# A change to a kernel

A Trainium2 kernel in raw Bass. Each change is traced through the code before it is run; then its result is given, and at the end why.

## The inputs

From the reference program:

~~~python
kernel_name = 'mk_flamingo_gated_d1_seqx_r4_d9c9ec'
~~~

The reference program's inputs, by name, type and shape:

~~~text
x: float32 [4, 512, 512]
ctx_1024: float32 [4, 512, 256]
g_xattn: float32 [1]
g_ffn: float32 [1]
L0_xattn_Wq: float32 [128, 256]
L0_xattn_bq: float32 [128]
L0_xattn_Wk: float32 [128, 256]
L0_xattn_bk: float32 [128]
L0_ffn_Wr: float32 [64, 512]
L0_ffn_router_bias: float32 [64]
L0_ffn_affinity: float32 [64, 4]
L0_ffn_te_W1: float32 [256, 512]
L0_ffn_te_b1: float32 [256]
L0_ffn_te_W2: float32 [4, 256]
L0_ffn_te_b2: float32 [4]
L0_ffn_Wg: float32 [64, 512, 128]
L0_ffn_Wu: float32 [64, 512, 128]
L0_ffn_Wd: float32 [64, 128, 512]
L0_ffn_Sg: float32 [2, 512, 512]
L0_ffn_Su: float32 [2, 512, 512]
L0_ffn_Sd: float32 [2, 512, 512]
~~~

## The kernel

This version passes the check below. Parts that the changes do not touch are left out, as marked.

~~~python
import numpy as np
import concourse.bass as bass
from concourse import mybir
from contextlib import ExitStack
B, T, D, C, DK = 4, 512, 512, 256, 128
E, F, KTOP, ND, NSH = 64, 128, 4, 4, 2
NT = B * T // 128
GMIN, GMAX = 16, 24
RANKS = B * T
RESULTS = KTOP * B * T
PAR = {}
def _layout():
    at = 0
    for name, w in (("wq", 256), ("wk", 256), ("bqk", 2), ("g", 2), ("ident", 128), ("rb", 64), ("wr", 256),
                    ("te1", 1024), ("tb1", 2), ("te2", 8), ("tb2", 4), ("aff", 256), ("iota", 64),
                    ("eoff", 64), ("half", 128), ("tri", 128), ("one", 128),
                    ("spill", 128), ("tile", 3), ("sum2", 64), ("sum4", 1), ("quad", 1)):
        PAR[name] = (at, at + w)
        at += w
    return at
PARW = _layout()
PAR0, PAR1 = PAR["wk"][1], PAR["ident"][1]
EVERY = 1
UNITS = [(0, 0, 3, 1), (1, 0, 3, 1), (1, 1, 2, 1), (3, 1, 2, 1)]
DISPATCH = (4, 12, 3)
PER_BATCH = 24
NYG = 5
STATIC_UNITS, TAIL_UNITS = 31, 16
RT, RP, CH, DW, TD = 20, 4, 22, 15, 9
LN_ORDER = [(1, 0), (1, 1), (2, 0), (1, 2), (2, 1), (1, 3), (2, 2), (2, 3)]
LN_STEPS = [5 if kind == 1 else 4 for kind, b in LN_ORDER]
class Sems:
    def __init__(self, nc, ctx):
        self.nc, self.ctx, self.all = nc, ctx, {}
    def __call__(self, name):
        if name not in self.all:
            self.all[name] = self.ctx.enter_context(self.nc.semaphore(name))
        return self.all[name]
class Chain:
    def __init__(self, e, sem, at=0):
        self.e, self.sem, self.n = e, sem, at
    def after(self, n=None):
        self.e.wait_ge(self.sem, self.n if n is None else n)
    def step(self, ins):
        ins.then_inc(self.sem, 1)
        self.n += 1
        return self.n
def shared_unit(u):
    b, r = divmod(u, PER_BATCH)
    if r < 16:
        return ("up" if r % 2 else "gate"), b, r // 2
    return ("rest" if r % 2 else "first"), b, (r - 16) // 2
def shared_group(kind, b, i):
    return 20 * b + (2 * i + (kind == "up") if kind in ("gate", "up") else 16 + i)
def first_part_banks():
    turn, done = [], [0]
    def take(name, b, n):
        turn.extend((name, b, i) for i in range(n))
    def unit(n):
        for u in range(done[0], done[0] + n):
            kind, b, i = shared_unit(u)
            if kind == "rest":
                assert len(turn) - turn.index(("first", b, i)) <= 8
            else:
                turn.append((kind, b, i))
        done[0] += n
    def qk(b):
        take("q", b, 1)
        take("k", b, 1)
    qk(0)
    qk(1)
    take("en", 0, 4)
    take("en", 1, 4)
    take("trA", 0, 4)
    take("skip", 1, 4)
    for b in range(B):
        if b:
            take("lg", b - 1, 1)
        take("xm", b, 4)
        if b + 2 < B:
            qk(b + 2)
        unit(UNITS[b][0])
        if b:
            take("pos", b - 1, 1)
        take("tr2", b, 4)
        if b + 2 < B:
            take("en", b + 2, 4)
        unit(UNITS[b][1])
        take("h1", b, 1)
        take("lgT", b, 1)
        unit(1)
        take("h2", b, 1)
        unit(UNITS[b][2] - 1)
        take("l2", b, 1)
        unit(UNITS[b][3])
    take("lg", B - 1, 1)
    unit(DISPATCH[0])
    take("pos", B - 1, 1)
    take("cnt", 0, 1)
    unit(DISPATCH[1])
    take("tab", 0, 1)
    unit(DISPATCH[2])
    return turn, {g: n for n, g in enumerate(turn)}
FIRST_UNITS = sum(sum(u) for u in UNITS) + sum(DISPATCH)
MIDDLE_UNITS = STATIC_UNITS + len(range(GMIN, GMAX + 1, EVERY))
assert FIRST_UNITS + MIDDLE_UNITS + TAIL_UNITS == PER_BATCH * B
def later_banks(place):
    order = [u for u in map(shared_unit, range(FIRST_UNITS, PER_BATCH * B)) if u[0] != "rest"]
    edge = order.index(shared_unit(FIRST_UNITS + MIDDLE_UNITS))
    where, last = {}, {}
    for n, g in enumerate(order):
        k = n % 2 if n < edge else (n - edge) % 8
        where[g] = (k, last.get(k), n >= edge)
        last[k] = g
    return where
def build(nc, x, xT_in, ctxT, par, wsh, wgu, wd, tok, out):
    fp32, i32 = mybir.dt.float32, mybir.dt.int32
    u32, bf16 = mybir.dt.uint32, mybir.dt.bfloat16
    ALU, ACT, AX = mybir.AluOpType, mybir.ActivationFunctionType, mybir.AxisListType
    ctx = ExitStack()
    with ctx:
        S = Sems(nc, ctx)
        def sb(name, shape, dt=fp32):
            return ctx.enter_context(nc.sbuf_tensor(name, shape, dt))
        P_ = sb("par_sb", [128, PARW])
        def p(name, a=0, b=None):
            lo, hi = PAR[name]
            return P_[:, lo + a:(hi if b is None else lo + b)]
        acc = sb("acc", [128, NT, D])
        xTm = sb("xTm", [128, B - 1, 4, T])
        hsm = sb("hsm", [128, 8, 512])
        shw = sb("shw", [128, NSH, 3, 4, 512])
        ar = sb("ar", [128, 17536])
        small = sb("small", [128, 96])
        info = sb("info", [128, 8], i32)
        rows_s = sb("rows_s", [128, 128], i32)
        rows_g = sb("rows_g", [128, 128], i32)
        tokid = sb("tokid", [128, KTOP, NT], i32)
        empty = rows_s
        rows_q = p("wq").bitcast(i32).rearrange("p (j n) -> p j n", j=4)
        def cut(t, a, shape):
            n = int(np.prod(shape))
            v = t[:, a:a + n]
            if len(shape) == 2:
                v = v.rearrange("p (a b) -> p a b", a=shape[0])
            return v
        xr = cut(ar, 0, [4, 512])
        cx = [cut(ar, 2048 + 1024 * i, [2, 512]) for i in range(2)]
        qks = [cut(ar, 4096, [2, 512]), cut(ar, 13312, [2, 512])]
        Am = [cut(ar, 5120 + 2048 * i, [4, 512]) for i in range(2)]
        AT = cut(ar, 9216, [4, 512])
        xn = [cut(ar, 11264 + 2048 * i, [4, 512]) for i in range(2)]
        lg, lb, ex, tmp = (cut(ar, 15360 + 256 * i, [4, E]) for i in range(4))
        Msum = ar[:, 16384:16896].bitcast(bf16).rearrange("p (a b) -> p a b", a=NT)
        Run = ar[:, 16896:17408].bitcast(bf16).rearrange("p (a b) -> p a b", a=NT)
        tri_one = ar[:, 17408:17536].bitcast(bf16)
        tri, one = tri_one[:, 0:128], tri_one[:, 128:256]
        lt = sb("lt", [128, 512])
        h1s = p("tri", 0, 256)
        xT = [xTm[:, b % 3, :, :] for b in range(B)]
        hs = [hsm[:, n, :] for n in range(8)]
        cnt = cut(ar, 15360, [6, E])
        cni = cnt[:, 4:6, :].bitcast(i32)
        two, tw2, over, rowt = (cut(ar, 15744 + 128 * i, [2, E]) for i in range(4))
        tc = cut(ar, 16256, [16, 2])
# ... lines 166 to 177 left out
        bank = [ctx.enter_context(nc.psum_tensor(f"bank{i}", [128, 512], fp32)) for i in range(8)]
        xnd = nc.dram_tensor("xnd", (NT * 128, D), fp32)
        tabd = nc.dram_tensor("tabd", (E * RANKS + 256, 1), i32)
        xnq = xnd.ap().rearrange("n (q d) -> (n q) d", q=4)
        yd = nc.dram_tensor("yd", (RESULTS + GMAX * 512, D), fp32)
# ... lines 183 to 208 left out
        def result_bank(t):
            return bank[(2, 3, 6, 7)[t % 4]]
        def whole(g):
            return 4 if g == 0 else 2 if g < GMIN else 3
        def nth_whole(g, i=0):
            return sum(map(whole, range(g))) + i
        def nth_spread(g, i=0):
            return 4 * g - nth_whole(g) + i - whole(g)
        def gathered(g, i):
            return sum(16 if i < whole(h) else 64 for h in range(g + 1))
        def bc(ap, shape):
            return ap.to_broadcast(shape)
        turn, place = first_part_banks()
        def bank_of(name, b, i=0):
            return bank[place[name, b, i] % 8]
        last_on = {n % 8: g for n, g in enumerate(turn)}
        later = later_banks(place)
        def shared_bank(kind, b, i):
            key = ("first" if kind == "rest" else kind, b, i)
            return bank_of(*key) if key in place else bank[later[key][0]]
        def ln_count(kind, b):
            return LN_ORDER.index((kind, b))
        def ln_end(n):
            return sum(LN_STEPS[:n + 1])
        def own_units(do):
            at = [0]
            def unit(n=1):
                for _ in range(n):
                    if at[0] < PER_BATCH * B:
                        do(*shared_unit(at[0]))
                        at[0] += 1
            return unit
        def group_units(g):
            return (g + 1) * STATIC_UNITS // GMIN - g * STATIC_UNITS // GMIN
        def end_units(j):
            return (j + 1) * TAIL_UNITS // NT - j * TAIL_UNITS // NT
        def tile_program(e, unit, work, last=None):
            for g in range(GMIN):
# ... lines 247 to 260 left out
        def sync_program(e):
            def load_x(b):
                e.dma_start(acc[:, 4 * b:4 * b + 4, :],
                            x[b].rearrange("(c p) d -> p c d", p=128)).then_inc(S(f"d_x{b}"), 16)
            def load_cx(b):
                if b >= 2:
                    e.wait_ge(S("qk"), 2 * (b - 2) + 2)
                for k in range(2):
                    e.dma_start(cx[b % 2][:, k, :], ctxT[b, :, k, :]).then_inc(S(f"d_cx{b % 2}{k}"), 16)
            def load_xr(b):
                if b:
                    e.wait_ge(S("xm"), 4 * b)
                e.dma_start(xr, xT_in[b]).then_inc(S("d_xr"), 16)
            def spread_A(b):
                z = b % 2
                e.wait_ge(S("at"), 2 * b + 2)
                e.wait_ge(S("ata"), 2 * b + 2)
                if b == 1:
                    e.wait_ge(S("trA"), 4)
                else:
                    e.wait_ge(S(f"d_sa{b - 1}"), 256)
                for q in range(4):
                    for j in range(4):
                        e.dma_start(Am[1 - z][32 * q:32 * q + 32, :, 128 * j:128 * j + 128],
                                    Am[z][32 * j:32 * j + 32, :, 128 * q:128 * q + 128]).then_inc(S(f"d_sa{b}"), 16)
# ... lines 286 to 314 left out
            def experts(t):
                reason = "the dispatch takes the minimum with the last expert"
                def pair(a, high):
                    return nc.values_load_multi_w_load_instructions(
                        info[t:t + 1, a:a + 2], engines=[mybir.EngineType.SP], min_val=0, max_val=high,
                        skip_runtime_bounds_check_because=reason)[1]
                return zip(pair(0, E - 1), pair(2, 1))
            def load_up(t):
                m, z = t // 2 % 2, t % 2
                if t >= 4:
                    e.wait_ge(S("eG"), t - 3)
                for c, (w, load) in enumerate(experts(t)):
                    e.dma_start(wup[4 * m + 2 * z + c], wgu[bass.ds(w, 1), :, :].rearrange("o p n -> (o p) n"),
                                cond=load).then_inc(S(f"d_wu{2 * m + z}"), 16)
            def load_down(t):
                m, z = t // 2 % 2, t % 2
                if t >= 4:
                    e.wait_ge(S("eY"), t - 3)
                for c, (w, load) in enumerate(experts(t)):
                    e.dma_start(wdn[4 * m + 2 * z + c], wd[bass.ds(w, 1), :, :].rearrange("o p n -> (o p) n"),
                                cond=load).then_inc(S(f"d_wd{2 * m + z}"), 16)
            e.wait_ge(S("xm"), 16)
            e.wait_ge(S("info"), 1)
            def work(g):
                for t in range(4 * g, 4 * g + 4):
                    load_up(t)
                if g == 1:
                    e.wait_ge(S("sh"), 36)
                if g:
                    last(g)
            def last(g):
                for t in range(4 * g - 4, 4 * g):
                    load_down(t)
            tile_program(e, lambda n=1: None, work, last)
            def load_results(j):
                if j >= NYG:
                    e.wait_ge(S("comb"), 4 * (j - NYG + 1))
                e.dma_start(yg[j % NYG], yd.ap()[512 * j:512 * j + 512, :].rearrange("(p k) d -> p k d", k=KTOP)
                            ).then_inc(S(f"d_yg{j % NYG}"), 16)
# ... lines 354 to 363 left out
        def pool_program(e):
# ... lines 365 to 367 left out
            def norm(kind, b):
                n = ln_count(kind, b)
                h = (n + 1) % 2
                m, s, r, nb = mv[:, h], rs[:, h, 0, :], rs[:, h, 1, :], rs[:, h, 2, :]
                e.wait_ge(S("ag"), 4 * n + 4)
                sd.step(e.tensor_scalar(s, m[:, :, 1], 1e-5, None, ALU.add))
                if n == 0:
                    e.wait_ge(S("mh"), 1)
                sd.after()
                sd.step(e.tensor_tensor(r, s, mhalf[:, :], ALU.pow))
                sd.after()
                if kind == 1:
                    q = slice(4 * b, 4 * b + 4)
                    if b == 0:
                        e.wait_ge(S("tanh"), 1)
                    sd.step(e.tensor_scalar(s1[:, q], r, tg1, None, ALU.mult))
                    sd.after()
                    sd.step(e.tensor_tensor(nb, m[:, :, 0], s1[:, q], ALU.mult))
                    sd.after()
                    sd.step(e.tensor_scalar(c1[:, q], nb, -1.0, None, ALU.mult))
                else:
                    sd.step(e.tensor_tensor(nb, m[:, :, 0], r, ALU.mult))
                    sd.after()
                    sd.step(e.tensor_scalar(nb, nb, -1.0, None, ALU.mult))
                assert sd.n == ln_end(n)
            def running(b):
                e.wait_ge(S("rt"), RT * (b + 1))
                for c in range(4):
                    j = 4 * b + c
                    if j == 0:
                        rp.step(e.memset(Run[:, 0, :], 0.0))
                    else:
                        rp.after()
                        rp.step(e.tensor_tensor(Run[:, j, :], Run[:, j - 1, :], Msum[:, j - 1, :], ALU.add))
            def scatter(b, first, last):
                if b == 0 and first == 0:
                    e.wait_ge(S("d_tab0"), 32)
                    e.wait_ge(S("d_tok"), 16)
                for k in range(first, last):
                    e.wait_ge(S("addr"), 4 * b + k + 1)
                    for c in range(4):
                        j = 4 * b + c
                        e.indirect_dma_start(tabd.ap()[:, :],
                                             bass.IndirectOffsetOnAxis(ap=sloti[:, k, j:j + 1], axis=0),
                                             tokid[:, k, j:j + 1], None).then_inc(S(f"d_sc{b}"), 16)
            def gather(t):
                g, i = divmod(t, 4)
                if g and i < whole(g - 1):
                    e.wait_ge(S("eT"), nth_whole(g - 1, i) + 1)
                elif g:
                    e.wait_ge(S("eV"), nth_spread(g - 1, i) + 1)
                if i < whole(g):
# ... lines 420 to 428 left out
            def store(t):
                e.wait_ge(S("eE"), t + 1)
                e.indirect_dma_start(yd.ap()[:, :], bass.IndirectOffsetOnAxis(ap=rows_s[:, t:t + 1], axis=0),
                                     ysb[t % 4], None).then_inc(S(f"d_y{t % 4}"), 16)
# ... lines 433 to 459 left out
            def gathers(g):
                for t in range(4 * g, 4 * g + 4):
                    gather(t)
            def stores(g):
                for t in range(4 * g, 4 * g + 4):
                    store(t)
            def work(g):
                if g + 1 < GMIN:
                    gathers(g + 1)
                elif g + 1 < GMAX:
                    n = e.value_load(info[0:1, 4:5], min_val=GMIN, max_val=GMAX)
                    with e.If(n > g + 1):
                        gathers(g + 1)
                if g:
                    stores(g - 1)
            def last(g):
                stores(g - 1)
                for t in range(4 * g - 4, 4 * g):
                    e.wait_ge(S(f"d_y{t % 4}"), 16 * g)
            tile_program(e, lambda n=1: None, work, last)
            e.nop().then_inc(S("yall"), 1)
        def scalar_program(e):
# ... lines 482 to 484 left out
            e.activation(small[:, 0:2], p("g"), ACT.Tanh).then_inc(S("tanh"), 1)
            def qk(b):
                e.wait_ge(S("qk"), 2 * b + 1)
                qs, ks = qks[b == 1][:, 0, :], qks[b == 1][:, 1, :]
                if b >= 2:
                    e.wait_ge(S("en"), 4 if b == 2 else 4 * b)
                e.activation(qs, bank_of("q", b)[:, :], ACT.Identity, bias=p("bqk", 0, 1)).then_inc(S("qs"), 1)
                e.wait_ge(S("qk"), 2 * b + 2)
                e.activation(ks, bank_of("k", b)[:, :], ACT.Identity, bias=p("bqk", 1, 2)).then_inc(S("ks"), 1)
            def energy(b):
                z = b % 2
                for m in range(4):
# ... lines 497 to 499 left out
                    if b:
                        e.wait_ge(S("ri"), 4 * (b - 1) + m + 1)
                    e.activation(Am[z][:, m, :], bank_of("en", b, m)[:, :], ACT.Exp, bias=nmx[:, m:m + 1],
                                 accum_out=sm[:, m:m + 1]).then_inc(S("exp"), 1)
                    if m % 2:
                        e.wait_ge(S("ri"), 4 * b + m + 1)
                        e.activation(Am[z][:, m, :], Am[z][:, m, :], ACT.Copy,
                                     scale=ri[:, m:m + 1]).then_inc(S("ata"), 1)
            def norm(kind, b):
                n = ln_count(kind, b)
                h = (n + 1) % 2
                r, nb = rs[:, h, 1, :], rs[:, h, 2, :]
                e.wait_ge(S("sd"), ln_end(n))
                if kind == 1:
                    for c in range(4):
                        a = acc[:, 4 * b + c, :]
                        e.activation(a, a, ACT.Identity,
                                     bias=c1[:, 4 * b + c:4 * b + c + 1]).then_inc(S("n1a"), 1)
                    return
                if b >= 2:
                    e.wait_ge(S("tr2"), 4 * (b - 2) + 4)
                    e.wait_ge(S(f"d_xn{b - 2}"), 16)
                e.wait_ge(S("x1"), 4 * b + 4)
                for c in range(2, 4):
                    e.activation(xn[b % 2][:, c, :], acc[:, 4 * b + c, :], ACT.Identity, bias=nb[:, c:c + 1],
                                 scale=r[:, c:c + 1]).then_inc(S("n2a"), 1)
            def turn_A(b):
                for n in range(4):
                    e.wait_ge(S("trA"), 4 * b + n + 1)
                    e.activation(AT[:, n, :], bank_of("trA", b, n)[:, :], ACT.Copy).then_inc(S("AT"), 1)
            def second_turn(b):
                for c in range(4):
                    e.wait_ge(S("tr2"), 4 * b + c + 1)
                    if c == 0 and b == B - 1:
                        e.wait_ge(S("sh"), 16)
                    e.activation(xT[b][:, :, 128 * c:128 * c + 128],
                                 bank_of("tr2", b, c)[:, :].rearrange("p (k t) -> p k t", k=4),
                                 ACT.Copy).then_inc(S("xT"), 1)
            def task_parts(b):
                e.wait_ge(S("h1"), b + 1)
                if b:
                    e.wait_ge(S("h2"), b)
                else:
                    e.wait_ge(S("tri"), 1)
                e.activation(h1s, bank_of("h1", b)[:, 0:256], ACT.Copy).then_inc(S("h1s"), 1)
            def logits(b):
                e.wait_ge(S("lgT"), b + 1)
                if b:
                    e.wait_ge(S("lg"), b)
                e.activation(lt[:, :], bank_of("lgT", b)[:, :], ACT.Copy).then_inc(S("lt"), 1)
            def task_hidden(b):
                e.wait_ge(S("h2"), b + 1)
                if b == 0:
                    e.wait_ge(S("d_par2"), 16)
                for j in range(2):
                    e.activation(small[:, 20 + 2 * b + j:21 + 2 * b + j], bank_of("h2", b)[:, j:j + 1], ACT.Gelu,
                                 bias=p("tb1", j, j + 1)).then_inc(S("gelu"), 1)
            def task_dist(b):
                e.wait_ge(S("td"), TD * b + 3)
                r = row[:, b, :]
                e.activation(r[:, 4:8], r[:, 0:4], ACT.Exp, bias=r[:, 9:10],
                             accum_out=r[:, 10:11]).then_inc(S("tde"), 1)
            def router(b):
                e.wait_ge(S("rt"), RT * b + 4)
                if b:
                    e.wait_ge(S("ch"), CH * b)
                e.activation(ex, tmp[:, :, :], ACT.Exp).then_inc(S("rexp"), 1)
            def shared(kind, b, i):
                if kind != "gate":
                    return
                g = shared_group(kind, b, i)
                e.wait_ge(S("sh"), g + 1)
                if b:
                    e.wait_ge(S("sh"), 20 * b)
                e.activation(hs[i], shared_bank(kind, b, i)[:, :], ACT.Silu).then_inc(S("silu"), 1)
            unit = own_units(shared)
            qk(0)
            qk(1)
            energy(0)
            turn_A(0)
            norm(1, 0)
            energy(1)
            norm(1, 1)
            for b in range(B):
                if b:
                    router(b - 1)
                norm(2, b)
                if b + 2 < B:
                    qk(b + 2)
                unit(UNITS[b][0])
                second_turn(b)
                if b + 2 < B:
                    assert UNITS[b][1] == 0
                    task_parts(b)
                    logits(b)
                    energy(b + 2)
                else:
                    unit(UNITS[b][1])
                    task_parts(b)
                    logits(b)
                unit(1)
                task_hidden(b)
                unit(UNITS[b][2] - 1)
                task_dist(b)
                if b + 2 < B:
                    norm(1, b + 2)
                unit(UNITS[b][3])
            router(3)
            unit(sum(DISPATCH))
            def turned(t):
                g, i = divmod(t, 4)
                e.wait_ge(S("eT"), nth_whole(g, i) + 1)
                if g:
                    e.wait_ge(S("eG"), t - 3)
                e.activation(xgT[i], bank[2 + i % 2][:, :].rearrange("p (k t) -> p k t", k=4),
                             ACT.Copy).then_inc(S("eX"), 1)
            def gated(t):
                e.wait_ge(S("eG"), t + 1)
                if t >= 2:
                    e.wait_ge(S("eH"), t - 1)
                e.activation(sg[t % 2], bank[4 + t % 2][:, 0:128], ACT.Silu).then_inc(S("eS"), 1)
            def work(g):
                for i in range(whole(g)):
                    turned(4 * g + i)
                for t in range(4 * g, 4 * g + 4):
                    gated(t)
            tile_program(e, unit, work)
            e.activation(small[:, 80:81], small[:, 0:1], ACT.Copy).then_inc(S("endA"), 1)
            for j in range(NT):
                unit(end_units(j))
        def vector_program(e):
            e.memset(empty[:, :], RESULTS).then_inc(S("zero"), 1)
            def norm(kind, b):
                n = ln_count(kind, b)
                h = (n + 1) % 2
                m, r = mv[:, h], rs[:, h, 1, :]
                if n >= 2:
                    k0, b0 = LN_ORDER[n - 2]
                    if k0 == 1:
                        e.wait_ge(S("sd"), ln_end(n - 2))
                    else:
                        e.wait_ge(S("n2a"), 2 * b0 + 2)
                        e.wait_ge(S("n2d"), 2 * b0 + 2)
                for c in range(4):
                    if kind == 1:
                        if c == 0:
                            e.wait_ge(S(f"d_x{b}"), 16)
                    else:
                        e.wait_ge(S("x1"), 4 * b + c + 1)
                    if n:
                        e.wait_ge(S("ag"), 4 * (n - 1) + c + 1)
                    e.bn_stats(stats[:, c, :], acc[:, 4 * b + c, :]).then_inc(S("bn"), 1)
                    e.wait_ge(S("bn"), 4 * n + c + 1)
                    e.bn_aggr(m[:, c, :], stats[:, c, :]).then_inc(S("ag"), 1)
                if kind == 2:
                    e.wait_ge(S("sd"), ln_end(n) - 2)
                    if b >= 2:
                        e.wait_ge(S("tr2"), 4 * (b - 2) + 4)
                        e.wait_ge(S(f"d_xn{b - 2}"), 16)
                    for c in range(2):
                        e.tensor_scalar(xn[b % 2][:, c, :], acc[:, 4 * b + c, :], m[:, c, 0:1], r[:, c:c + 1],
                                        ALU.subtract, ALU.mult).then_inc(S("n2d"), 1)
            def energy(b):
                z = b % 2
                def highest(m):
                    e.wait_ge(S("en"), 4 * b + m + 1)
                    if b:
                        e.wait_ge(S("nmx"), 4 * (b - 1) + m + 1)
                    e.reduce_max(mx[:, m:m + 1], bank_of("en", b, m)[:, :], AX.X).then_inc(S("mx"), 1)
                    e.wait_ge(S("mx"), 4 * b + m + 1)
                    if b:
                        e.wait_ge(S("exp"), 4 * (b - 1) + m + 1)
                    e.tensor_scalar(nmx[:, m:m + 1], mx[:, m:m + 1], -1.0, None, ALU.mult).then_inc(S("nmx"), 1)
                highest(0)
                for m in range(4):
                    if m < 3:
                        highest(m + 1)
                    e.wait_ge(S("exp"), 4 * b + m + 1)
                    if b:
                        if m % 2:
# ... lines 680 to 687 left out
            def turn_A(b):
                e.wait_ge(S(f"d_sa{b}"), 256)
                e.wait_ge(S("xm"), 4 * b)
                for m in range(4):
                    e.transpose(AT[:, :, 128 * m:128 * m + 128].rearrange("p k (j s) -> p k j s", j=4),
                                Am[1 - b % 2][:, m, :].rearrange("p (j k f) -> p k j f", j=4, k=4)
                                ).then_inc(S("AT"), 1)
            def mixed(b):
                for c in range(4):
                    a = acc[:, 4 * b + c, :]
                    e.wait_ge(S("xm"), 4 * b + c + 1)
                    e.wait_ge(S("n1a"), 4 * b + c + 1)
                    e.scalar_tensor_tensor(a, bank_of("xm", b, c)[:, :], s1[:, 4 * b + c:4 * b + c + 1], a, ALU.mult,
                                           ALU.add).then_inc(S("x1"), 1)
            def second_turn(b):
                xm = small[:, 4 + 4 * b:8 + 4 * b]
                for c in range(4):
                    e.wait_ge(S("xT"), 4 * b + c + 1)
                    if b and c == 0:
                        e.wait_ge(S("xms"), 6 * b)
                    e.tensor_reduce(xp[:, c, :], xT[b][:, :, 128 * c:128 * c + 128], AX.X, ALU.add).then_inc(S("xms"), 1)
                e.wait_ge(S("xms"), 6 * b + 4)
                e.tensor_reduce(xm, xp[:, :, :].rearrange("p c k -> p k c"), AX.X, ALU.add).then_inc(S("xms"), 1)
                e.wait_ge(S("xms"), 6 * b + 5)
                e.tensor_scalar(xm, xm, 1.0 / T, None, ALU.mult).then_inc(S("xms"), 1)
            td = Chain(e, S("td"))
            def task_dist(b):
# ... lines 715 to 728 left out
                for n in range(1, 4):
                    td.after()
                    td.step(e.scalar_tensor_tensor(d, aff[0:1, n, :], r[:, 12 + n:13 + n], d, ALU.mult, ALU.add))
            rt = Chain(e, S("rt"))
            ch = Chain(e, S("ch"))
            def router(b):
                pb = bank_of("lg", b)
                iota = bc(p("iota").unsqueeze(1), [128, 4, E])
                def index(k):
                    return bc(i8f[:, 4 * b:4 * b + 4, k:k + 1], [128, 4, E])
                e.wait_ge(S("lg"), b + 1)
                if b:
                    ch.after()
                rt.step(e.tensor_copy(lg[:, :, :], pb[:, 0:256].rearrange("p (c e) -> p c e", c=4)))
                rt.after()
                t0 = rt.step(e.tensor_tensor(lb[:, :, :], lg[:, :, :], bc(p("rb").unsqueeze(1), [128, 4, E]), ALU.add))
                rt.step(e.tensor_reduce(rmx[:, :], lg[:, :, :], AX.X, ALU.max))
                rt.after()
                if b:
                    e.wait_ge(S("rexp"), b)
                rt.step(e.tensor_tensor(tmp[:, :, :], lg[:, :, :], bc(rmx[:, :].unsqueeze(2), [128, 4, E]),
                                        ALU.subtract))
                for c in range(4):
                    rt.after(t0)
                    rt.step(e.max(v8[:, c, :], lb[:, c, :]))
                    rt.after()
                    rt.step(e.max_index(i8[:, c, :], v8[:, c, :], lb[:, c, :]))
                rt.after()
                rt.step(e.tensor_copy(i8f[:, 4 * b:4 * b + 4, :], i8[:, :, :]))
                M = Msum[:, 4 * b:4 * b + 4, :]
                for k in range(4):
                    rt.after()
                    rt.step(e.tensor_tensor(M if k == 0 else lg, iota, index(k), ALU.is_equal))
                    if k:
                        rt.after()
                        rt.step(e.tensor_tensor(M, M, lg, ALU.add))
                assert rt.n == RT * (b + 1)
            def ranked(b):
                e.wait_ge(S("pos"), b + 1)
                rt.after()
                ch.step(e.tensor_tensor(lb, bank_of("pos", b)[:, 0:256].rearrange("p (c e) -> p c e", c=4),
                                        bc(p("eoff").unsqueeze(1), [128, 4, E]), ALU.add))
            def chosen(b, first, last):
                if first == 0:
                    e.wait_ge(S("rexp"), b + 1)
                    ch.step(e.tensor_reduce(Zs[:, 4 * b:4 * b + 4], ex, AX.X, ALU.add))
                for k in range(first, last):
                    q = slice(4 * b, 4 * b + 4)
                    ch.after()
                    ch.step(e.tensor_tensor(lg, bc(p("iota").unsqueeze(1), [128, 4, E]),
                                            bc(i8f[:, 4 * b:4 * b + 4, k:k + 1], [128, 4, E]), ALU.is_equal))
                    ch.after()
                    ch.step(e.tensor_tensor(tmp, lg, lb, ALU.mult))
                    ch.after()
                    ch.step(e.tensor_reduce(slot[:, k, q], tmp, AX.X, ALU.add))
                    ch.after()
                    e.tensor_copy(sloti[:, k, q], slot[:, k, q]).then_inc(S("addr"), 1)
                    ch.step(e.tensor_tensor(tmp, lg, ex, ALU.mult))
                    ch.after()
                    ch.step(e.tensor_reduce(Es[:, k, q], tmp, AX.X, ALU.add))
                assert ch.n == CH * b + 2 + 5 * last
            def shared(kind, b, i):
                if kind == "up":
# ... lines 792 to 795 left out
                if kind == "rest":
# ... lines 797 to 799 left out
                    if b < 3:
                        e.wait_ge(S("x1"), 4 * b + i + 1)
                    elif i < 3:
                        e.wait_ge(S("comb"), 4 * done[0])
                    else:
# ... lines 805 to 810 left out
            def dispatch():
                def t(i):
                    return tc[:, i, :]
                def one_of(i, n=0):
                    return tc[:, i, n:n + 1]
                def wide(ap):
                    return bc(ap.unsqueeze(2), [128, 2, E])
                def along(ap):
                    return bc(ap.unsqueeze(1), [128, 2, E])
                m8, jt, j0 = (p("tile", i, i + 1) for i in range(3))
                ti = tc.bitcast(i32)
                pc = bank_of("cnt", 0)
                e.wait_ge(S("cnt"), 1)
                ch.after()
                dp.step(e.tensor_scalar(cni[:, 0, :], pc[:, 0:64], 63.0, None, ALU.add))
                dp.after()
                dp.step(e.tensor_scalar(cni[:, 1, :], cni[:, 0, :], 6, None, ALU.arith_shift_right))
                dp.after()
                dp.step(e.tensor_scalar(cnt[:, 0, :], cni[:, 1, :], 0.0, None, ALU.max))
                src, step = 0, 1
                while step < 64:
                    dst = 1 if src != 1 else 2
                    dp.after()
                    dp.step(e.tensor_copy(cnt[:, dst, 0:step], cnt[:, src, 0:step]))
                    dp.step(e.tensor_tensor(cnt[:, dst, step:64], cnt[:, src, step:64], cnt[:, src, 0:64 - step],
                                            ALU.add))
                    src, step = dst, 2 * step
                incl, halves = cnt[:, src, :], cnt[:, 0, :]
                unit(2)
                dp.after()
# ... lines 841 to 893 left out
            def weighting():
                dp.after()
                ch.after()
                dw.step(e.reciprocal(wz[:, 0, :], Zs[:, :]))
                for k in range(4):
# ... lines 899 to 921 left out
            for b in range(B):
# ... lines 923 to 926 left out
                if b + 1 < B:
                    turn_A(b + 1)
                unit(UNITS[b][0])
                if b:
                    ranked(b - 1)
                second_turn(b)
                if b + 2 < B:
                    energy(b + 2)
                unit(UNITS[b][1])
                if b:
                    chosen(b - 1, 0, 2)
                unit(UNITS[b][2])
                task_dist(b)
                if b + 2 < B:
                    norm(1, b + 2)
                if b:
                    chosen(b - 1, 2, 4)
                unit(UNITS[b][3])
            router(3)
            unit(DISPATCH[0])
            ranked(3)
            chosen(3, 0, 4)
            unit(3)
            dispatch()
            unit(DISPATCH[1] - 5)
            row_tables()
            unit(DISPATCH[2])
            def spread(t):
                g, i = divmod(t, 4)
                e.wait_ge(S(f"d_g{i}"), gathered(g, i))
                if g:
                    e.wait_ge(S("eG"), t - 3)
                e.transpose(xgT[i].rearrange("p k (j s) -> p k j s", j=4),
                            xg[i].rearrange("p (j f k) -> p k j f", j=4, k=4)).then_inc(S("eV"), 1)
            def hidden_turned(g):
                e.wait_ge(S("eHT"), g + 1)
                if g:
                    e.wait_ge(S("eY"), 4 * g)
                e.tensor_copy(hT, bank[5][:, :]).then_inc(S("eHX"), 1)
            def hidden(t):
                e.wait_ge(S("eS"), t + 1)
                if t >= 4:
                    e.wait_ge(S("eHT"), t // 4)
                e.tensor_tensor(hh[t % 4], sg[t % 2], bank[4 + t % 2][:, 128:256], ALU.mult).then_inc(S("eH"), 1)
            def lowered(t):
                e.wait_ge(S("eY"), t + 1)
                if t >= 4:
                    e.wait_ge(S(f"d_y{t % 4}"), 16 * (t // 4))
                e.tensor_copy(ysb[t % 4], result_bank(t)[:, :]).then_inc(S("eE"), 1)
            def work(g):
                for i in range(whole(g), 4):
                    spread(4 * g + i)
                if g:
                    hidden_turned(g - 1)
                for t in range(4 * g, 4 * g + 4):
                    hidden(t)
                if g:
                    for t in range(4 * g - 4, 4 * g):
                        lowered(t)
                if g == 2:
                    weighting()
            def last(g):
                hidden_turned(g - 1)
                for t in range(4 * g - 4, 4 * g):
                    lowered(t)
            tile_program(e, unit, work, last)
            e.tensor_copy(small[:, 81:82], small[:, 0:1]).then_inc(S("endV"), 1)
            for j in range(NT):
                e.wait_ge(S(f"d_yg{j % NYG}"), 16 * (j // NYG + 1))
                for k in range(4):
                    f = 4 * j + k
                    a = acc[:, j, :]
                    if k:
                        e.wait_ge(S("comb"), f)
                    elif j < 15:
                        e.wait_ge(S("shacc"), j + 1)
                    e.scalar_tensor_tensor(a, yg[j % NYG][:, k, :], wts[:, k, j:j + 1], a, ALU.mult,
                                           ALU.add).then_inc(S("comb"), 1)
                done[0] = j + 1
                unit(end_units(j))
        def tensor_program(e):
            def emptied(name, b, i):
                return {"q": ("qs", b + 1), "k": ("ks", b + 1), "en": ("exp", 4 * b + i + 1),
                        "trA": ("AT", 4 * b + i + 1), "xm": ("x1", 4 * b + i + 1),
                        "tr2": ("xT", 4 * b + i + 1), "h1": ("h1s", b + 1), "lgT": ("lt", b + 1),
                        "h2": ("gelu", 2 * b + 2), "l2": ("td", TD * b + 1),
                        "lg": ("rt", RT * b + 1), "skip": ("exp", 4 * b + i + 1), "cnt": ("dp", 1), "pos": ("ch", CH * b + 1),
                        "tab": ("tabs", 3),
                        "gate": ("silu", 8 * b + i + 1), "up": ("hs", 8 * b + i + 1),
                        "first": ("shacc", 4 * b + i + 1)}[name]
            def take(name, b, i=0):
                n = place[name, b, i]
                if n >= 8:
                    sem, v = emptied(*turn[n - 8])
                    e.wait_ge(S(sem), v)
                return bank_of(name, b, i)
            def take_over(k):
                sem, v = emptied(*last_on[k])
                e.wait_ge(S(sem), v)
            def qk(b):
                z = b % 2
                if b == 0:
                    e.wait_ge(S("d_par0"), 16)
                pq, pk = take("q", b), take("k", b)
                e.wait_ge(S(f"d_cx{z}0"), 16 * (b // 2 + 1))
                e.matmul(pq[:, :], p("wq", 0, 128), cx[z][:, 0, :], start=True, stop=False)
                e.matmul(pk[:, :], p("wk", 0, 128), cx[z][:, 0, :], start=True, stop=False)
                e.wait_ge(S(f"d_cx{z}1"), 16 * (b // 2 + 1))
                e.matmul(pq[:, :], p("wq", 128, 256), cx[z][:, 1, :], start=False, stop=True).then_inc(S("qk"), 1)
                e.matmul(pk[:, :], p("wk", 128, 256), cx[z][:, 1, :], start=False, stop=True).then_inc(S("qk"), 1)
            def energy(b):
                qs, ks = qks[b == 1][:, 0, :], qks[b == 1][:, 1, :]
                e.wait_ge(S("qs"), b + 1)
                e.wait_ge(S("ks"), b + 1)
                for m in range(4):
                    pb = take("en", b, m)
                    e.matmul(pb[:, :], qs[:, 128 * m:128 * m + 128], ks, start=True, stop=True).then_inc(S("en"), 1)
            def four(pb, ins, sem):
                for c in range(4):
                    t = e.transpose(pb[:, 128 * c:128 * c + 128], ins[c], p("ident"))
                t.then_inc(S(sem), 1)
            def turn_A(b):
                z = b % 2
                e.wait_ge(S("d_par"), 16)
                e.wait_ge(S("at"), 2 * b + 2)
                e.wait_ge(S("ata"), 2 * b + 2)
                for n in range(4):
                    four(take("trA", b, n), [Am[z][:, m, 128 * n:128 * n + 128] for m in range(4)], "trA")
            def mixed(b):
                e.wait_ge(S("d_xr"), 16 * (b + 1))
                e.wait_ge(S("AT"), 4 * b + 4)
                for c in range(4):
                    pb = take("xm", b, c)
                    for n in range(4):
                        t = e.matmul(pb[:, :], xr[:, n, 128 * c:128 * c + 128], AT[:, n, :], start=n == 0,
                                     stop=n == 3)
                    t.then_inc(S("xm"), 1)
            def second_turn(b):
                z = b % 2
                for c in range(4):
                    if c < 2:
                        e.wait_ge(S("n2d"), 2 * b + c + 1)
                    else:
                        e.wait_ge(S("n2a"), 2 * b + c - 1)
                    four(take("tr2", b, c), [xn[z][:, c, k:512:4] for k in range(4)], "tr2")
            def task_hidden(b):
                e.wait_ge(S("xms"), 6 * b + 6)
                if b == 0:
                    e.wait_ge(S("d_par2"), 16)
                pb = take("h1", b)
                for k in range(4):
                    t = e.matmul(pb[32 * k:32 * k + 32, 0:256], bc(small[:, 4 + 4 * b + k:5 + 4 * b + k], [128, 32]),
                                 te1[:, k, :], start=True, stop=True)
                t.then_inc(S("h1"), 1)
            def logits(b):
                w0 = PAR["wr"][0]
                e.wait_ge(S("xT"), 4 * b + 4)
                pb = take("lgT", b)
                for n in range(2):
                    for h in range(2):
                        k = 2 * h + n
                        t = e.matmul(pb[64 * h:64 * h + 64, :], P_[:, w0 + 64 * k:w0 + 64 * k + 64], xT[b][:, k, :],
                                     start=n == 0, stop=n == 1)
                t.then_inc(S("lgT"), 1)
            def task_sums(b):
                e.wait_ge(S("h1s"), b + 1)
                pb = take("h2", b)
                for j in range(2):
                    t = e.matmul(pb[:, j:j + 1], h1s[:, 128 * j:128 * j + 128], p("sum4"), start=True, stop=True)
                t.then_inc(S("h2"), 1)
            def task_dist(b):
                e.wait_ge(S("gelu"), 2 * b + 2)
                pb = take("l2", b)
                for j in range(2):
                    t = e.matmul(pb[0:1, 0:4], small[:, 20 + 2 * b + j:21 + 2 * b + j], te2[:, j, :], start=j == 0,
                                 stop=j == 1)
                t.then_inc(S("l2"), 1)
            def router(b):
                e.wait_ge(S("lt"), b + 1)
                e.wait_ge(S("td"), TD * b + 9)
                pb = take("lg", b)
                e.matmul(pb[:, 0:256], p("half")[0:1, :], bc(row[:, b, 16:80].unsqueeze(1), [1, 4, E]), start=True,
                         stop=False)
                for c in range(4):
                    t = e.matmul(pb[:, 64 * c:64 * c + 64], lt[:, 128 * c:128 * c + 128], p("sum2"), start=False,
                                 stop=c == 3)
                t.then_inc(S("lg"), 1)
            def shared(kind, b, i):
                pb = shared_bank(kind, b, i)
                if (kind, b, i) in place:
                    take(kind, b, i)
                elif kind != "rest":
                    k, old, at_end = later[kind, b, i]
                    if old:
                        sem, v = emptied(*old)
                        e.wait_ge(S(sem), v)
                    elif at_end:
                        e.wait_ge(S("endA"), 1)
                        e.wait_ge(S("endV"), 1)
                    else:
                        take_over(k)
                if kind in ("gate", "up"):
                    s, c = divmod(i, 4)
                    e.wait_ge(S("xT"), 4 * b + 4)
                    e.wait_ge(S(f"d_sh{s}"), 16)
                    for k in range(4):
                        t = e.matmul(pb[:, :], shw[:, s, int(kind == "up"), k, 128 * c:128 * c + 128], xT[b][:, k, :],
                                     start=k == 0, stop=k == 3)
                    t.then_inc(S("sh"), 1)
                else:
                    e.wait_ge(S("hs"), 8 * b + (4 if kind == "first" else 8))
                    for n in (range(4) if kind == "first" else range(4, 8)):
                        t = e.matmul(pb[:, :], hs[n][:, 128 * i:128 * i + 128], shw[:, n // 4, 2, n % 4, :],
                                     start=n == 0, stop=n == 7)
                    if kind == "rest":
                        t.then_inc(S("sh"), 1)
            unit = own_units(shared)
            def ranks(b):
                e.wait_ge(S("tri"), 1)
                e.wait_ge(S("rt"), RT * (b + 1))
                e.wait_ge(S("rp"), RP * (b + 1))
                pb = take("pos", b)
                q = slice(4 * b, 4 * b + 4)
                e.matmul(pb[:, 0:256], tri, Msum[:, q, :], start=True, stop=False)
                e.matmul(pb[:, 0:256], one, Run[:, q, :], start=False, stop=True).then_inc(S("pos"), 1)
            def counts():
                pc = take("cnt", 0)
                e.matmul(pc[:, 0:64], one, Run[:, NT - 1, :], start=True, stop=False)
                e.matmul(pc[:, 0:64], one, Msum[:, NT - 1, :], start=False, stop=True).then_inc(S("cnt"), 1)
            def row_tables():
                e.wait_ge(S("rowt"), 2)
                pb = take("tab", 0)
                slots = two.rearrange("p a b -> p (a b)")
                e.transpose(pb[:, 0:128], slots, p("ident"))
                late = p("ident").rearrange("p (g i) -> p g i", i=4)[:, :, 2:4]
                for j in range(4):
                    t = e.matmul(pb[:, 128 + 64 * j:192 + 64 * j].rearrange("p (g i) -> p g i", i=2),
                                 slots4[:, j, :, :].rearrange("p q s -> p (q s)"), late,
                                 start=True, stop=True)
                t.then_inc(S("tabT"), 1)
            qk(0)
            qk(1)
            energy(0)
            energy(1)
            turn_A(0)
            for b in range(B):
                if b:
                    router(b - 1)
                mixed(b)
                if b + 2 < B:
                    qk(b + 2)
                unit(UNITS[b][0])
                if b:
                    ranks(b - 1)
                second_turn(b)
                if b + 2 < B:
                    energy(b + 2)
                unit(UNITS[b][1])
                task_hidden(b)
                logits(b)
                unit(1)
                task_sums(b)
                unit(UNITS[b][2] - 1)
                task_dist(b)
                unit(UNITS[b][3])
            router(3)
            unit(DISPATCH[0])
            ranks(3)
            counts()
            unit(DISPATCH[1])
            row_tables()
            unit(DISPATCH[2])
            def turn_tile(t):
                g, i = divmod(t, 4)
                e.wait_ge(S(f"d_g{i}"), gathered(g, i))
                if i >= 2:
                    e.wait_ge(S("eX"), nth_whole(g, i - 2) + 1)
                elif g:
                    e.wait_ge(S("eX"), nth_whole(g))
                else:
                    take_over(2 + i)
                if g >= 2 and i < 2:
                    e.wait_ge(S("eE"), t - 7)
                four(bank[2 + i % 2], [xg[i][:, k:512:4] for k in range(4)], "eT")
            def up_tile(t):
                g, i = divmod(t, 4)
                xx, pb = xgT[i], bank[4 + t % 2]
                e.wait_ge(S(f"d_wu{i}"), 32 * (g + 1))
                if i < whole(g):
                    e.wait_ge(S("eX"), nth_whole(g, i) + 1)
                else:
                    e.wait_ge(S("eV"), nth_spread(g, i) + 1)
                if t >= 2:
                    e.wait_ge(S("eH"), t - 1)
                else:
                    take_over(4 + t)
                if g and i == 1:
                    e.wait_ge(S("eHX"), g)
                for k in range(4):
                    for c in range(2):
                        m = e.matmul(pb[64 * c:64 * c + 64, 0:256], xx[:, k, 64 * c:64 * c + 64],
                                     wup[2 * i + c][:, 256 * k:256 * k + 256], start=k == 0, stop=k == 3)
                m.then_inc(S("eG"), 1)
            def turn_hidden(g):
                e.wait_ge(S("eH"), 4 * g + 4)
                four(bank[5], hh, "eHT")
            def down_tile(t):
                g, i = divmod(t, 4)
                e.wait_ge(S(f"d_wd{i}"), 32 * (g + 1))
                e.wait_ge(S("eHX"), g + 1)
                if i >= 2 and g:
                    e.wait_ge(S("eE"), t - 3)
                elif i >= 2:
                    take_over(4 + i)
                for c in range(2):
                    m = e.matmul(result_bank(t)[64 * c:64 * c + 64, :], hT[:, 128 * i + 64 * c:128 * i + 64 * c + 64],
                                 wdn[2 * i + c], start=True, stop=True)
                m.then_inc(S("eY"), 1)
            def down(g, turns):
                e.wait_ge(S("eX"), turns)
                for t in range(4 * g, 4 * g + 4):
                    down_tile(t)
            def work(g):
                t = 4 * g
                turn_tile(t)
                turn_tile(t + 1)
                if g:
                    turn_hidden(g - 1)
                for i in range(2, whole(g)):
                    turn_tile(t + i)
                for i in range(4):
                    up_tile(t + i)
                if g:
                    down(g - 1, nth_whole(g + 1))
            def last(g):
                turn_hidden(g - 1)
                down(g - 1, nth_whole(g))
# ... lines 1264 to 1268 left out
        def _(e):
            sync_program(e)
        @block.gpsimd
        def _(e):
            pool_program(e)
        @block.scalar
        def _(e):
            scalar_program(e)
        @block.vector
        def _(e):
            vector_program(e)
        @block.tensor
        def _(e):
            tensor_program(e)
def kernel(**inputs):
# ... lines 1284 to 1288 left out
    def put(name, v):
        lo, hi = PAR[name]
        par[:, lo:hi] = np.broadcast_to(v, (128, hi - lo))
    def rows(m, k):
        return m.reshape(k, 128, -1).transpose(1, 0, 2).reshape(128, -1)
# ... lines 1294 to 1311 left out
    put("sum2", np.tile(np.eye(64, dtype=f), (2, 1)))
# ... lines 1313 to 1331 left out
    args = [nc.dram_tensor(n, v.shape, mybir.dt.from_np(v.dtype), kind="ExternalInput").ap()
            for n, v in arrays.items()]
    o = nc.dram_tensor("out_0", (B, T, D), mybir.dt.float32, kind="ExternalOutput").ap()
# ... lines 1335 to 1338 left out
~~~

## The check

Each version is built for the chip and then run in the instruction-level simulator with its race detector on. The run must end, and the outputs must be finite and agree with the reference within bounds. A version can fail by a data race, a semaphore race, a deadlock, NaN or inf, wrong values, a read of memory that it has not written, or a refusal by the build. The simulator fills memory that was never written with NaN and refuses most reads of bytes that still belong to an earlier tile. The race detector takes semaphore waits and drains, with what follows from them, as order. Queue order serves between TensorE's matmuls and transposes, except in the row-tile case below; on another engine it does not order a compute instruction's write after an earlier compute instruction's read, whatever the distance. It also counts as data races, when nothing orders them, two engines on one PSUM bank and 32-partition quadrant, reads included; two matmuls from different row tiles of one tiling mode into one bank and quadrant; and two Pool instructions in which different Q7 cores both read or both write the same 16 partitions, the cores being counted from each operand's start partition. A wait on an engine's compute instruction covers its earlier compute instructions. Most reads of SBUF or PSUM bytes last written under another tensor's name are refused, padding included.

## Change 1, to the kernel above

~~~diff
--- before.py
+++ after.py
@@ -21,11 +21,11 @@
 PARW = _layout()
 PAR0, PAR1 = PAR["wk"][1], PAR["ident"][1]
 EVERY = 1
-UNITS = [(0, 0, 3, 1), (1, 0, 3, 1), (1, 1, 2, 1), (3, 1, 2, 1)]
+UNITS = [(0, 0, 3, 1), (2, 0, 3, 1), (2, 1, 2, 1), (3, 1, 2, 1)]
 DISPATCH = (4, 12, 3)
 PER_BATCH = 24
 NYG = 5
-STATIC_UNITS, TAIL_UNITS = 31, 16
+STATIC_UNITS, TAIL_UNITS = 29, 16
 RT, RP, CH, DW, TD = 20, 4, 22, 15, 9
 LN_ORDER = [(1, 0), (1, 1), (2, 0), (1, 2), (2, 1), (1, 3), (2, 2), (2, 3)]
 LN_STEPS = [5 if kind == 1 else 4 for kind, b in LN_ORDER]
@@ -77,8 +77,9 @@
         if b:
             take("lg", b - 1, 1)
         take("xm", b, 4)
-        if b + 2 < B:
-            qk(b + 2)
+        if b == 0:
+            qk(2)
+            qk(3)
         unit(UNITS[b][0])
         if b:
             take("pos", b - 1, 1)
@@ -584,10 +585,12 @@
                 if b:
                     router(b - 1)
                 norm(2, b)
-                if b + 2 < B:
-                    qk(b + 2)
+                if b == 0:
+                    qk(2)
                 unit(UNITS[b][0])
                 second_turn(b)
+                if b == 0:
+                    qk(3)
                 if b + 2 < B:
                     assert UNITS[b][1] == 0
                     task_parts(b)
@@ -1173,8 +1176,9 @@
                 if b:
                     router(b - 1)
                 mixed(b)
-                if b + 2 < B:
-                    qk(b + 2)
+                if b == 0:
+                    qk(2)
+                    qk(3)
                 unit(UNITS[b][0])
                 if b:
                     ranks(b - 1)
~~~

### Trace

1. The diff, hunk by hunk.
- Hunk 1: `UNITS` becomes `[(0,0,3,1),(2,0,3,1),(2,1,2,1),(3,1,2,1)]` and `STATIC_UNITS` goes from 31 to 29. It moves shared units over PSUM banks and over the semaphores `sh`, `silu`, `hs`, `shacc`.
- Hunk 2: `first_part_banks` takes q2, k2, q3 and k3 all at b = 0, which renumbers the bank turns.
- Hunk 3: the scalar program runs `qk(2)` before `second_turn(0)` and `qk(3)` after it. This touches `qks`, `qs`, `ks`, and the waits on `qk` and `en`.
- Hunk 4: the tensor program runs `qk(2)` and `qk(3)` after `mixed(0)`. This touches `cx`, two more banks, and `qk`.

2. Unit totals. UNITS now sums to 4 + 6 + 6 + 7 = 23, and DISPATCH adds 19, so `FIRST_UNITS` = 42. `MIDDLE_UNITS` = 29 + 9 = 38 and the tail is 16. The sum is 96 = 24 * 4, so the module assertion holds. The edge lies at 80, where it lay before (40 + 40).

3. Does `assert len(turn) - turn.index(("first", b, i)) <= 8` hold? Units done after b = 0, 1, 2 are 4, 10, 16. At b = 3, `unit(3)` does units 16, 17, 18: first0, rest0, first1. Then pos(2) and four tr2(3) are taken, and unit 19 is rest1, at distance 6. Unit 20 is first2, then h2, then unit 21 is rest2, at distance 2. Unit 22 is first3, then lg(3), then unit 23 is rest3, at distance 2. Unit 40 is first0 of batch 1 and unit 41 its rest, both in the last group of three. All are at most 8. The scalar `assert UNITS[b][1] == 0` holds for b = 0 and 1. The build assertions that are printed do not stop the kernel.

4. Does xT[3] replace xT[0] too soon? Scalar `second_turn(3)` waits `sh` >= 16. The tensor queue has issued units 0 to 15 by the end of b = 2, so those increments come without any help from b = 3. Closed by `if c == 0 and b == B - 1: e.wait_ge(S("sh"), 16)`.

5. The new turn list, by index:
- 0 to 3: q0, k0, q1, k1
- 4 to 7: en(0,0..3)
- 8 to 11: en(1,0..3)
- 12 to 15: trA(0,0..3)
- 16 to 19: skip(1,0..3)
- 20 to 23: xm(0,0..3)
- 24 to 27: q2, k2, q3, k3
- 28 to 31: tr2(0,0..3), since `unit(0)` adds nothing
- 32 to 35: en(2,0..3)
- 36, 37: h1(0), lgT(0)

6. Are the banks of q3 and k3 free when written? q3 is turn 26, bank 2, and `take` waits for turn[18] = skip(1,2), that is `exp` >= 4 + 2 + 1 = 7. The last user of bank 2 is en(1,2) at turn 10, which scalar `energy(1)` empties with its seventh `exp`. k3 is turn 27, bank 3, and waits `exp` >= 8 in the same way. Scalar runs `energy(1)` before `norm(2, 0)`, so both waits can be met.

7. The inputs of tensor `qk(3)`. z = 1, so it waits `d_cx10` and `d_cx11` >= 32. `load_cx(3)` waits `qk` >= 4, which qk(0) and qk(1) supply, before it overwrites cx[1]. Where the sync program calls `load_cx(3)` is left out, so its place relative to other sync waits is not judged. If the load arrives, tensor `qk(3)` raises `qk` to 8.

8. The destination of scalar `qk(3)`. `qks[b == 1]` picks qks[0] for b = 2 and again for b = 3. The result of `qk(2)` therefore lies in the same buffer until tensor `energy(2)` has read it. Is it overwritten early? The line `e.wait_ge(S("en"), 4 if b == 2 else 4 * b)` demands `en` >= 12 for b = 3. `en` reaches 4 with energy(0), 8 with energy(1), and 12 only when the fourth matmul of energy(2) finishes. The wait keeps the data intact and creates no race, but scalar now depends on all of energy(2).

9. Does tensor `energy(2)` need anything from scalar `qk(3)`? Its `qs` >= 3 and `ks` >= 3 at the head are met by scalar `qk(2)`. Its banks, through `take("en", 2, m)`:
- m = 0, turn 32: waits turn[24] = q2, `qs` >= 3. Met.
- m = 1, turn 33: waits turn[25] = k2, `ks` >= 3. Met.
- m = 2, turn 34: waits turn[26] = q3, for which `emptied` gives `("qs", b + 1)` = `qs` >= 4.
- m = 3, turn 35: waits turn[27] = k3, `ks` >= 4.

The fourth `qs` is posted only by the first activation of scalar `qk(3)`. That activation follows the wait for `en` >= 12. With m = 2 blocked, `en` stands at 10.

10. The cycle: TensorE waits at en(2,2) for `qs` >= 4, ScalarE waits in `qk(3)` for `en` >= 12, and `en` 11 and 12 come only from the blocked TensorE stream. Could another engine post either semaphore? Every printed increment of `en` is in tensor `energy` and every printed increment of `qs` is in scalar `qk`. In `energy(2)` the left-out lines of scalar `energy` (497 to 499) come after `qk(3)` on that queue and could not run. The wait for `en` also stands ahead of the q activation in program order, so the increment cannot slip in front of it.

11. Comparison with the passing order. There only q2 and k2 were taken at b = 0, so en(2,0..3) were turns 30 to 33 and waited for xm(0,2), xm(0,3), q2 and k2. None of these depends on `en` >= 12. Scalar `qk(3)` came at b = 1, after energy(2) had been issued on tensor. The cycle is new.

12. Is the stuck point reached? tr2(0,c) takes turns 28 to 31 and waits for xm(0,c), `x1` >= c + 1, from vector `mixed(0)`. Scalar `second_turn(0)` waits `tr2` 1 to 4, which tensor posts before energy(2). Nothing printed prevents both engines from arriving at the cycle. An earlier stop behind the hidden place of `load_cx(3)` would also be a hang.

13. Weighing. The build assertions hold, the early bank reuse is ordered by `exp`, and the reuse of qks[0] is guarded. The circular wait between `qs` >= 4 and `en` >= 12 depends on no timing and is met on every schedule, long before outputs exist. The forecast is a deadlock in batch 0's part of the program.

Verdict before the run: it deadlocks (chance of passing: 2 in 100).

### Result

The version deadlocked.

~~~text
DeadlockException: Deadlock detected!
simulate(): machine quiescent with 27 timeline(s) still parked — deadlock:
  core 0 I-100: parked on SemWait { wait: SyncWait { sync_type: semaphore, id: 110, ant_name: Some("at"), wait_mode: sem_ge_imm, wait_value: Some(6), wait_reg: None }, receive_overhead_ns: 0 }
  core 0 I-10567: parked on SemWait { wait: SyncWait { sync_type: semaphore, id: 180, ant_name: Some("exp"), wait_mode: sem_ge_imm, wait_value: Some(9), wait_reg: None }, receive_overhead_ns: 11 }
  core 0 I-12765: parked on SemWait { wait: SyncWait { sync_type: semaphore, id: 177, ant_name: Some("qs"), wait_mode: sem_ge_imm, wait_value: Some(4), wait_reg: None }, receive_overhead_ns: 29 }
  core 0 I-7760: parked on SemWait { wait: SyncWait { sync_type: semaphore, id: 153, ant_name: Some("ag"), wait_mode: sem_ge_imm, wait_value: Some(16), wait_reg: None }, receive_overhead_ns: 35 }
[cut]
~~~

## Trying a fix

Steps 9 and 10 found it: the parked `qs` 4 is TensorE at en(2,2), bank 2 holding q3. ScalarE's `en` 12 wait is in the cut part; `exp` 9 is a consequence. Tensor q3 and k3 must follow energy(2), still in batch 0, since `qks[0]` is shared.

~~~diff
--- before.py
+++ after.py
@@ -80,5 +80,4 @@
         if b == 0:
             qk(2)
-            qk(3)
         unit(UNITS[b][0])
         if b:
@@ -87,4 +86,6 @@
         if b + 2 < B:
             take("en", b + 2, 4)
+        if b == 0:
+            qk(3)
         unit(UNITS[b][1])
         take("h1", b, 1)
@@ -1179,5 +1180,4 @@
                 if b == 0:
                     qk(2)
-                    qk(3)
                 unit(UNITS[b][0])
                 if b:
@@ -1186,4 +1186,6 @@
                 if b + 2 < B:
                     energy(b + 2)
+                if b == 0:
+                    qk(3)
                 unit(UNITS[b][1])
                 task_hidden(b)
~~~

en(2,0..3) return to turns 30 to 33, which wait for xm(0,2), xm(0,3), q2 and k2, so `en` reaches 12 without ScalarE `qk(3)`. q3 and k3 take turns 34 and 35 and wait for `xT` 1 and 2, posted before that call. From turn 36 the numbering stays that of the failing version. The extra units of batches 1 and 2 have not run yet, and left-out waits could hide a second fault; the printed waits show none. Chance of passing: 82 in 100.

The patched version passed the check.

The run confirms that with tensor `qk(3)` behind `energy(2)` every wait is met, the added units of batches 1 and 2 included; the patched version was not run on a chip. This cures the fault. It gives up q3 and k3 ahead of `second_turn(0)`. "must follow energy(2)" is too strong: the matmuls could stay early if the bank order in `first_part_banks` let energy(2) avoid their two banks.

## Why change 1 failed

The rule comes from the code: a semaphore wait whose increment lies behind it in the cycle is never met. Before the change, batch 0 took no bank for q3 or k3, and scalar `qk(3)` came a batch later, so its wait for all of energy(2) was harmless. The Trainium skill's hang guide names unsatisfiable waits as a cause of hangs, so a chip would hang too.

The trace in hindsight. Steps 9 and 10 decided it, and both hold.

Step 6 is false in "empties with its seventh `exp`": scalar `energy(1)` posts four, and the one meant is its third, the seventh overall. The awaited value 7 is right.

Step 7 left the place of `load_cx(3)` open because the sync lines are omitted. The tensor engine parked inside energy(2), after its `qk(3)`, shows that the load arrived, and the patched version asks for it later still.

To carry over. When an operation is moved earlier in a rotating PSUM bank order, find which later matmul inherits its bank, and check that the evacuation it waits for does not itself wait for that matmul or one behind it.
